# A change to a kernel

A Trainium2 kernel in raw Bass. Each change is traced through the code before it is run; then its result is given, and at the end why.

## The inputs

The reference program's inputs, by name, type and shape:

~~~text
L0_attn_x: float32 [4, 512, 128]
L0_attn_Wq: float32 [128, 128]
L0_attn_bq: float32 [128]
L0_attn_Wk: float32 [128, 128]
L0_attn_bk: float32 [128]
L0_attn_Wv: float32 [128, 128]
L0_attn_bv: float32 [128]
L0_attn_Wo: float32 [128, 128]
L0_attn_bo: float32 [128]
L0_ffn_W_r: float32 [128, 128]
L0_ffn_W_k: float32 [128, 128]
L0_ffn_W_v: float32 [128, 128]
L0_ffn_mu_r: float32 [128]
L0_ffn_mu_k: float32 [128]
L0_c: float32 [4, 128]
L0_wmod: float32 [128, 768]
~~~

## The kernel

This version passes the check below. Parts that the changes do not touch are left out, as marked.

~~~python
import struct
from contextlib import ExitStack
import concourse.bass as bass
from concourse import mybir
F32 = mybir.dt.float32
BF16 = mybir.dt.bfloat16
ACT = mybir.ActivationFunctionType
ALU = mybir.AluOpType
AX = mybir.AxisListType
P = 128
EPS = 1e-5
GATE_FLOOR = 0.25
MASKED = -1e30
ONES = struct.unpack("<f", struct.pack("<I", 0x3F803F80))[0]
def adaln_block(nc, x, Wq, bq, Wk, bk, Wv, bv, Wo, bo, W_r, W_k, W_v, mu_r, mu_k, c, wmod, out):
    B, S, E = x.shape
    D = 8
    NT = S // P
    BLK = 64
    NB = S // BLK
    REACH = P // BLK
    WIN = 2 * REACH + 1
    PAIRS = E // D // 2
    GP = 4
    NG = PAIRS // GP
    NGROUPS = B * NG
    STEPS = NGROUPS * NB
    PARTS = 3
    PRODUCTS = [(0, 0), (0, 1), (0, 2), (1, 0), (1, 1), (2, 0)]
    MAX_ROW = len(PRODUCTS)
    VW = 32
    RING = 4
    LAG = 1
    UNITS = GP * NB // 2
    WARM = 20, 7, 5, 42
    WARM_BETWEEN = 2
    WARM_ROWS = 6
    OPENING = UNITS - 1
    CAUGHT_UP = [[(UNITS - 1, UNITS), (UNITS + 1,)], [(UNITS + 2,), (UNITS + 3,)], [(UNITS + 6,), (UNITS + 7,)]]
    BETWEEN = UNITS + 4, UNITS + 5
    EXTRA = 12, 13
    ORDER = {(False, False, False): (3, 2), (False, False, True): (1, 2), (False, True, False): (3, 1), (False, True, True): (2, 0),
             (True, False, False): (2, 2), (True, False, True): (1, 2), (True, True, False): (3, 1), (True, True, True): (1, 2)}
    assert E == P and S % P == 0 and NG * GP == PAIRS and GP * VW == P
    STATS, DEVIATION, NORMAL, NORMAL_END, TURN, Q, K, V, Q_END, K_END = range(10)
    PREPARE_AT = {2: [9, 11, 12, 13, 14, 15, 17, 19, 16, 18], 3: [15, 16, 19, 20, 22, 23, 25, 32, 24, 27]}
    (COLUMNS, SPREAD, SIZE, FLOOR, SPREAD_END, SIZE_END, FLOOR_END, BIAS, TURN_WEIGHTS, GATED, FOLD, FOLD_END) = range(12)
    GATES_AT = [2, 3, 4, 5, 6, 7, 8, 9, 9, 10, 28, 30]
    (OUT_TURN, OUT, STATS2, DEVIATION2, NORMAL2, NORMAL2_END, TURN2, DIFFERENCE, MIX_GATE, MIX_KEY, GATE, KEY, SQUARE,
     VALUE, SUM) = range(15)
    FINISH_AT = {0: [20, 21, 22, 23, 26, 27, 28, 29, 30, 31, 31, 33, 33, 35, 36],
                 1: [36, 38, 39, 40, 41, 42, 44, 45, 46, 47, 47, 49, 49, 52, 53],
                 2: [51, 53, 54, 54, 55, 55, 57, 58, 58, 58, 60, 61, 61, 63, 64]}
    MOVES_AT = {1: [(5, Q, 1), (6, K, 1), (7, Q_END, 1), (9, K_END, 1)],
                2: [(15, Q, 0), (17, Q_END, 0), (18, K, 0), (19, K_END, 0), (20, Q, 1), (21, Q_END, 1), (22, K, 1), (23, K_END, 1)],
                3: [(24, Q, 0), (26, Q_END, 0), (27, K, 0), (28, K_END, 0), (29, Q, 1), (30, Q_END, 1), (31, K, 1), (32, K_END, 1)]}
    COPIES_AT = {2: 10, 3: 11}
    ROWS_FROM = 3 * P
    HALF = NT // 2
    FINISHES = [(0, 0, NT), (1, 0, NT), (2, 0, NT), (3, 0, HALF), (3, HALF, NT)]
    HURRIED = B - 2
    TAIL = [(3, OUT_TURN), (3, OUT), (4, OUT_TURN), (3, STATS2), (3, DEVIATION2), (4, OUT), (4, STATS2), (4, DEVIATION2),
            (3, NORMAL2), (3, TURN2), (4, NORMAL2), (3, GATE), (4, TURN2), (3, KEY), (3, SQUARE), (4, GATE), (4, KEY),
            (4, SQUARE), (3, VALUE), (3, SUM), (4, VALUE), (4, SUM)]
    WARM_END = {(4, OUT): 14, (3, TURN2): 4}
    TILES_TO = [NT, 2 * NT, 3 * NT, 3 * NT + HALF, 4 * NT]
    ctx = ExitStack()
    with ctx:
        def sb(name, shape, dt=F32):
            return ctx.enter_context(nc.sbuf_tensor(name, shape, dt))
        def sem(name):
            return ctx.enter_context(nc.semaphore(name))
        pe, dve, act, pool, sp = nc.tensor, nc.vector, nc.scalar, nc.gpsimd, nc.sync
        xt = sb("xt", [P, B * NT, E])
        w_in = sb("w_in", [P, 7, E])
        wqk = sb("wqk", [P, 2, E])
        wT = sb("wT", [P, 7, E])
        wo_gated = sb("wo_gated", [P, B, E])
# ... lines 79 to 86 left out
        siluT = sb("siluT", [P, B])
        modT = sb("modT", [P, 4, B])
        g_sign = sb("g_sign", [P, 2, B * E])
        gates = sb("gates", [P, B, 2, E])
# ... lines 91 to 94 left out
        band = sb("band", [P, 4, BLK], BF16)
        minus_half = sb("minus_half", [P, NT])
        fills = sb("fills", [P, 2])
        zero_col, ones_col = fills[:, 0:1], fills[:, 1:2]
        warm = sb("warm", [P, 1])
        stats = sb("stats", [P, 2, NT, 6])
# ... lines 101 to 121 left out
        h2 = sb("h2", [P, 1 + S])
# ... lines 123 to 128 left out
        ps = ctx.enter_context(nc.psum_tensor("ps", [P, 4, 2, 512], F32))
        ps_sum = ps[:, 3, 1, :]
# ... lines 131 to 137 left out
        MIX, SMALL, COPIES = 4 * 16, 5 * 16, 4 * 16
        MOVES = len(PRODUCTS) * 16
        OUTS = len(FINISHES) * 16
        slot_full = [sem(f"slot_full{n}") for n in range(4)]
        PLACE = {}
# ... lines 143 to 164 left out
        def full(*key):
            slot, bank, count = PLACE[key]
            return slot_full[slot], count
        def bank_of(*key):
            slot, bank, count = PLACE[key]
            return ps[:, slot, bank, :]
        def slot_of(*key):
            return ps[:, PLACE[key][0], :, :]
        def window(i):
            lo, hi = max(i - REACH, 0), min(i + REACH + 1, NB)
            return lo, hi, BLK * (lo - i + REACH), BLK * (hi - i + REACH)
        def group(n):
            return divmod(n, NG)
        def max_units(s, half):
            if s < len(CAUGHT_UP):
                return list(CAUGHT_UP[s][half])
            first = UNITS + 4 + 2 * (s - 1) + half + sum(s > extra for extra in EXTRA)
            return [u for u in range(first, first + 1 + (half and s in EXTRA)) if u < NGROUPS * UNITS]
        def split_at(s):
            return [(n, h) for n in range(1, NGROUPS) for h in range(2) if s == NB * (n - 1) + 3 + 4 * h - ((n, h) > (2, 0))]
        def turned_at(s, half):
            return [] if half else split_at(s - 1)
        def opening_at(q):
            return {2: [TURN], 5: [V], 12: [Q]}.get(q, [])
        def preparing_at(s):
            return [(1, stage) for at, stage in enumerate((K, Q_END, K_END)) if s == at] + [(b, stage) for b, steps in PREPARE_AT.items() for stage, at in enumerate(steps) if s == at]
        def moving_at(s):
            return [(b, stage, g) for b, moves in MOVES_AT.items() for at, stage, g in moves if s == at]
        def gating_at(s):
            return [stage for stage, at in enumerate(GATES_AT) if s == at]
        def finishing_at(s):
            return [(f, stage) for f, steps in FINISH_AT.items() for stage, at in enumerate(steps) if s == at]
        def passing_at(s):
            return bool({stage for b, stage in preparing_at(s) if b > 1} & {TURN, Q, K, V} or normalised_at(s)
                        or set(gating_at(s)) & {COLUMNS, SPREAD, SPREAD_END, TURN_WEIGHTS}
                        or {stage for f, stage in finishing_at(s)} & {OUT_TURN, OUT, TURN2, GATE, KEY, VALUE})
        def order_at(s):
            if s % NB == LAG or not max_units(s, 1):
                return 3, 2
            return ORDER[tuple(passing_at(t) for t in (s - 1, s, s + 1))]
        def normalised_at(s):
            found = [(n, 0, NT) for n in range(NGROUPS - 1) if s == NB * (n + 1) + 2 + (n == NGROUPS - 2)]
            return found + [(NGROUPS - 1, 0, HALF)] * (s == STEPS - 1)
        def ended_at(s):
            n, i = divmod(s, NB)
            if n == NGROUPS - 1 and i == NB // 2 - 1 + REACH:
                return [(n, 0, HALF)]
            return [(n, HALF if n == NGROUPS - 1 else 0, NT)] * (i == NB - 1)
        FULL_HIGH = slice(1, WIN, WIN - 2), slice(0, 3, 2)
        LOW_HIGH = slice(0, WIN, WIN - 1), slice(1, 3)
        LOW_FULL = slice(0, WIN - 1, WIN - 2), slice(1, 4, 2)
        LOW, HIGH = (slice(0, 1), slice(1, 2)), (slice(WIN - 1, WIN), slice(2, 3))
        def edges(i):
            return HIGH if i < REACH else LOW if i >= NB - REACH else LOW_HIGH
        def words(t):
            return t.rearrange("p a s -> p (a s)").bitcast(F32)
        def first_norm(b):
            if b == 1:
                return mean_var1[:, :, :], rstd1[:, :], xn1[:, :, :]
            return mean_var[:, 0, :, :], rstd[:, 0, :], xn[:, 0, :, :]
        def pe_program():
# ... lines 226 to 234 left out
            def unit(*key):
                slot = units[0] % 3
                units[0] += 1
                return ps[:, slot, :, :], place(key, slot, (0, 1))
            def bank(*key, at=(3, 0), roomy=False):
                slot, n = divmod(spare[0] % 6, 2) if roomy else at
                spare[0] += roomy
                return ps[:, slot, n, :], place(key, slot, (n,))
            def keep_warm(times, to):
                for t in range(times):
                    pe.transpose(to[:, 0:P], identF[:, :], identF[:, :])
            def turn_first(b, at=(3, 0)):
                pe.wait_ge(xn_set, NT * (b + 1))
                to, filled = bank("xnT", b, at=at)
                for t in range(NT):
                    e = pe.transpose(to[:, t * P:(t + 1) * P], first_norm(b)[2][:, t, :], identF[:, :])
                e.then_inc(filled)
            def project(b, k, at=(3, 0)):
                if k == 0:
                    pe.wait_ge(hT_set, b + 1)
                    if b == 0:
                        pe.wait_ge(wqk_set, 2)
                to, filled = bank("qk", b, k, at=at)
                pe.matmul(to, wqk[:, k, :], hT[:, b % 2, :], start=True, stop=True).then_inc(filled)
            def project_v(b, at=(3, 0)):
                if b == 0:
                    pe.wait_ge(v_w_in, 16)
                to, filled = bank("v", b, at=at)
                for i in range(NB):
                    for m in range(2):
                        e = pe.matmul(to[BLK * m:BLK * (m + 1), BLK * i:BLK * (i + 1)], hT[:, b % 2, BLK * i:BLK * (i + 1)],
                                      w_in[:, 2, :].rearrange("c (p m d) -> c m p d", m=2, d=D)[:, m, :, :],
                                      start=True, stop=True)
                e.then_inc(filled)
            def prepare(b, stage):
                if stage == TURN:
                    turn_first(b)
                elif stage in (Q, K):
                    project(b, stage - Q, at=(3, 1) if (b, stage) == (1, K) else (3, 0))
                elif stage == V:
                    project_v(b)
            def masked_in_place(to, m, half, masks):
                where, kinds = masks
                wide = to[BLK * half:BLK * (half + 1), m, 0:WIN * BLK].rearrange("p (w s) -> p w s", w=WIN)
                half_rows = slice(BLK * m, BLK * (m + 1))
                pe.matmul(wide[:, where, :], identB[half_rows, half_rows], band[half_rows, kinds, :], start=True, stop=False,
                          skip_group_check=True)
# ... lines 282 to 310 left out
            def turn_maxima(n, h, to):
                pe.wait_ge(parts_set, 2 * n + h + 1)
                return pe.transpose(to[0:2 * PARTS * GP * NB // 4, 0:P // 2].bitcast(BF16),
                                    max_parts[:, h, :, :, :, :].rearrange("p i m c a -> p (i m c a)"), identB[:, :])
# ... lines 315 to 355 left out
            def normalise(n, t0, t1):
                pe.wait_ge(sums_out, n + 1 + (t0 > 0))
                to, filled = bank("sums", n, t0, roomy=t0 > 0)
                for t in range(t0, t1):
                    e = pe.transpose(to[:, t * P:(t + 1) * P], sums_T[:, n % 2, t * P:(t + 1) * P], identF[:, :])
                e.then_inc(filled)
            def gate(stage):
                if stage == COLUMNS:
                    pe.wait_ge(wmod_rest_in, 16)
                    to, filled = bank("mod2")
                    for k, j in enumerate((3, 4)):
                        e = pe.matmul(to[:, k * B:(k + 1) * B], wmod_sb[:, j * E:(j + 1) * E], siluT[:, :], start=True, stop=True)
                    e.then_inc(filled)
                elif stage in (SPREAD, SPREAD_END):
                    k = (stage - SPREAD) // (SPREAD_END - SPREAD)
                    to, filled = bank("gates", k)
                    for t in range(2):
                        b = 2 * k + t
                        e = pe.matmul(to[:, t * 2 * E:(t + 1) * 2 * E], siluT[:, b:b + 1].to_broadcast([P, P]),
                                      wmod_sb[:, :].rearrange("p (k e) -> p k e", k=6)[:, 2::3, :], start=True, stop=True)
                    e.then_inc(filled)
                elif stage == TURN_WEIGHTS:
                    pe.wait_ge(mix_in, MIX)
                    to, filled = bank("mixes")
                    for k in range(3):
                        e = pe.transpose(to[:, k * E:(k + 1) * E], w_in[:, 4 + k, :], identF[:, :])
                    e.then_inc(filled)
            def finish(f, stage):
                b, t0, t1 = FINISHES[f]
                if stage == OUT_TURN:
                    pe.wait_ge(o_set, NG * b + NG + (t0 > 0))
                    to, filled = bank("o", f, roomy=b == B - 1)
                    for t in range(t0, t1):
                        e = pe.transpose(to[:, t * P:(t + 1) * P], o_tok[:, t, :], identF[:, :])
                    e.then_inc(filled)
                elif stage == OUT:
                    pe.wait_ge(oT_set, f + 1)
                    if f == 0:
                        pe.wait_ge(gated_set, 2)
                    to, filled = bank("wo", f, roomy=b == B - 1)
                    for t in range(t0, t1):
                        e = pe.matmul(to[:, t * P:(t + 1) * P], o_T[:, t * P:(t + 1) * P], wo_gated[:, b, :],
                                      start=True, stop=True)
                    e.then_inc(filled)
                elif stage == TURN2:
                    pe.wait_ge(xn2_set, TILES_TO[f])
                    to, filled = bank("xn2T", f, roomy=b == B - 1)
                    for t in range(t0, t1):
                        e = pe.transpose(to[:, t * P:(t + 1) * P], xn[:, 1, t, :], identF[:, :])
                    e.then_inc(filled)
                elif stage == GATE:
                    pe.wait_ge(h2_set, f + 1)
                    if f == 0:
                        pe.wait_ge(wT_set, 3)
                    if b < B - 1:
                        pe.wait_ge(mixed_set, 2 * f + 1)
                    else:
                        pe.wait_ge(wT_set, 7)
                    to, filled = bank("r", f, roomy=b == B - 1)
                    for t in range(t0, t1):
                        if b < B - 1:
                            e = pe.matmul(to[:, t * P:(t + 1) * P], mixed[:, 0, t * P:(t + 1) * P], wT[:, 5, :],
                                          start=True, stop=True)
                        for before in range(2 if b == B - 1 else 0):
                            e = pe.matmul(to[:, t * P:(t + 1) * P], h2[:, 1 - before + t * P:1 - before + (t + 1) * P],
                                          wT[:, before, :], start=before == 0, stop=before == 1, skip_group_check=True)
                    e.then_inc(filled)
                elif stage == KEY:
                    if b < B - 1:
                        pe.wait_ge(mixed_set, 2 * f + 2)
                    to, filled = bank("k2", f, roomy=b == B - 1)
                    if b < B - 1:
                        e = pe.matmul(to, wT[:, 6, :], mixed[:, 1, :], start=True, stop=True)
                    for before in range(2 if b == B - 1 else 0):
                        e = pe.matmul(to[:, P * t0:P * t1], wT[:, 2 + before, :], h2[:, 1 - before + P * t0:1 - before + P * t1],
                                      start=before == 0, stop=before == 1)
                    e.then_inc(filled)
                elif stage == VALUE:
                    pe.wait_ge(sq_set, f + 1)
                    to, filled = bank("v2", f, roomy=b == B - 1)
                    for t in range(t0, t1):
                        e = pe.matmul(to[:, t * P:(t + 1) * P], k_sq[:, t * P:(t + 1) * P], wv_gated[:, b, :],
                                      start=True, stop=True)
                    e.then_inc(filled)
            pe.wait_ge(identF_set, 1)
            keep_warm(WARM[0], ps_sum)
            pe.wait_ge(silu_set, 1)
            to, filled = bank("c", at=(0, 0))
            pe.transpose(to[:, 0:B], c_tmp[:, 1, :], identF[0:B, 0:B]).then_inc(filled)
            keep_warm(WARM[1], ps_sum)
            pe.wait_ge(siluT_set, 1)
            pe.wait_ge(wmod_in, 16)
            to, filled = bank("mod", at=(0, 1))
            for k in range(2):
                e = pe.matmul(to[:, k * B:(k + 1) * B], wmod_sb[:, k * E:(k + 1) * E], siluT[:, :], start=True, stop=True)
            e.then_inc(filled)
            turn_first(0, at=(1, 1))
            pe.wait_ge(small_in, SMALL)
            pe.wait_ge(turned_set, 1)
            to, filled = bank("cols", at=(1, 0))
            pe.transpose(to[:, 0:2], rows_turned[:, :], identF[0:2, 0:2])
            pe.transpose(to[:, 8:13], rows[:, :], identF[0:5, 0:5]).then_inc(filled)
            keep_warm(WARM[2], ps_sum)
            project(0, 0, at=(2, 0))
            project(0, 1, at=(2, 1))
            project_v(0, at=(3, 1))
            keep_warm(WARM[3], ps[:, 3, 0, :])
            def passing(s):
                for b, stage in preparing_at(s):
                    if b > 1:
                        prepare(b, stage)
                for stage in gating_at(s):
                    gate(stage)
                for f, stage in finishing_at(s):
                    finish(f, stage)
                for n, t0, t1 in normalised_at(s):
                    normalise(n, t0, t1)
            def first_rows(h):
                to, filled = bank("rows", 0, h)
                turn_maxima(0, h, to[:, ROWS_FROM:]).then_inc(filled)
# ... lines 476 to 481 left out
            prepare(1, K)
            for s in range(STEPS + LAG):
                if s == REACH:
                    for q in BETWEEN:
                        max_scores(q)
                    pe.wait_ge(rows_out, 2)
                    keep_warm(WARM_ROWS, ps[:, 3, 0, :])
                sums_behind, passing_behind = order_at(s)
                for unit_of_step in range(4):
# ... lines 491 to 507 left out
        def act_program():
            def modulated(b):
                if b == 0:
                    act.wait_ge(modT_set, 2)
                elif b >= 2:
                    act.wait_ge(*full("v", b - 2))
                act.wait_ge(*full("xnT", b))
                act.activation(hT[:, b % 2, :], bank_of("xnT", b), ACT.Identity, bias=modT[:, 0, b:b + 1],
                               scale=modT[:, 1, b:b + 1]).then_inc(hT_set)
            def split_first(b, k):
                if k == 0 and b == 0:
# ... lines 519 to 529 left out
                if b:
                    act.activation(qk32[:, k, :], made, ACT.Identity, bias=bias).then_inc(hi_set)
                act.activation(qk_parts_of[b % 2][:, k, 0, :], made, ACT.Identity, bias=bias).then_inc(hi_set)
            def split_second(b, k):
                act.wait_ge(rest_set, 2 * b + k + 1)
                act.copy(qk_parts_of[b % 2][:, k, 1, :], qk_rest[:, k, :]).then_inc(mid_set)
            def values(b):
                act.wait_ge(vals_set, 2 * (b + 1))
                act.wait_ge(*full("v", b))
                act.copy(vals[b][0:BLK, :, :, 0:D],
                         bank_of("v", b)[0:BLK, :].rearrange("p (i h d) -> p i h d", i=NB, d=D)).then_inc(v0_set)
                if b < 2:
                    act.copy(vals[b][BLK:P, :, :, 16:16 + D],
                             bank_of("v", b)[BLK:P, :].rearrange("p (i h d) -> p i h d", i=NB, d=D)).then_inc(v1_set)
            def prepare(b, stage):
                if stage == TURN:
                    modulated(b)
                elif stage in (Q, K):
                    split_first(b, stage - Q)
                elif stage == V:
                    values(b)
                elif stage in (Q_END, K_END):
                    split_second(b, stage - Q_END)
            def move_maxima(n, h):
# ... lines 554 to 556 left out
                act.wait_ge(*full("rows", n, h))
                act.copy(max_rows[:, h, :], bank_of("rows", n, h)[0:2 * PARTS * GP * NB // 4, ROWS_FROM:ROWS_FROM + P // 2].bitcast(BF16)).then_inc(rows_out)
            def exp_scores(s, half):
                lo, hi, c0, c1 = window(s % NB)
# ... lines 561 to 563 left out
                act.activation(probs[:, s % RING, half::2, c0:c1], slot_of("exp", s, half)[:, :, c0:c1], ACT.Exp).then_inc(probs_set)
            def sums(n, t0, t1, s):
                if n >= 2:
                    act.wait_ge(*full("sums", n - 2, 0))
                act.wait_ge(pv_done, s + 1)
                act.copy(sums_T[:, n % 2, P * t0:P * t1], ps_sum[:, P * t0:P * t1]).then_inc(sums_out)
            def gate(stage):
                if stage == TURN_WEIGHTS:
                    act.wait_ge(cols_set, 5)
                    act.wait_ge(*full("mixes"))
                    act.copy(wT[:, 4, :], bank_of("mixes")[:, 2 * E:3 * E]).then_inc(wT_set)
                    for k in range(2):
                        act.copy(wT[:, 5 + k, :], bank_of("mixes")[:, k * E:(k + 1) * E]).then_inc(wT_set)
                elif stage in (FOLD, FOLD_END):
                    k = (stage - FOLD) // (FOLD_END - FOLD)
                    act.wait_ge(wT_set, 3)
                    for before in range(2):
                        act.activation(wT[:, 2 * k + before, :], wT[:, 5 + k, :], ACT.Identity,
                                       scale=cols[:, 3 + k + 2 * before:4 + k + 2 * before]).then_inc(wT_set)
            def finish(f, stage):
                b, t0, t1 = FINISHES[f]
                ts, columns = slice(t0, t1), slice(P * t0, P * t1)
                before = min(f - 1, 2)
                if stage == OUT_TURN:
                    if f:
                        act.wait_ge(*full("wo", before))
                    act.wait_ge(*full("o", f))
                    act.activation(o_T[:, columns], bank_of("o", f)[:, columns], ACT.Identity, bias=cols[:, 2:3],
                                   scale=2.0).then_inc(oT_set)
                elif stage == TURN2:
                    if f == 0:
                        act.wait_ge(h2_zero, 1)
                        act.wait_ge(mod2_set, 2)
                    else:
                        act.wait_ge(mixed_set, 2 * min(f, B - 1))
                    act.wait_ge(*full("xn2T", f))
                    act.activation(h2[:, 1 + P * t0:1 + P * t1], bank_of("xn2T", f)[:, columns], ACT.Identity,
                                   bias=modT[:, 2, b:b + 1], scale=modT[:, 3, b:b + 1]).then_inc(h2_set)
                elif stage == GATE:
                    if f:
                        act.wait_ge(y_set, before + 1)
                    act.wait_ge(*full("r", f))
                    act.activation(gate_r[:, ts, :].rearrange("p t e -> p (t e)"), bank_of("r", f)[:, columns], ACT.Tanh,
                                   scale=0.5).then_inc(r_set)
                elif stage == KEY:
                    if f:
                        act.wait_ge(x2_set, before + 1)
                    act.wait_ge(*full("k2", f))
                    act.activation(k_relu[:, columns], bank_of("k2", f)[:, columns], ACT.Relu).then_inc(relu_set)
                elif stage == SQUARE:
                    if f:
                        act.wait_ge(*full("v2", before))
                    act.wait_ge(relu_set, f + 1)
                    act.square(k_sq[:, columns], k_relu[:, columns]).then_inc(sq_set)
# ... lines 618 to 640 left out
            for s in range(STEPS + LAG + 1):
                if s == STEPS - NB + LAG:
                    sums(NGROUPS - 2, 0, NT, s - LAG - 1)
                if s < STEPS:
                    exp_scores(s, 0)
                if s == 1:
                    move_maxima(0, 1)
                    place_maxima(act, 0, 1)
                for n, h in turned_at(s, 0):
                    move_maxima(n, h)
                for n, t0, t1 in ended_at(s - LAG - 1) if s > LAG else []:
                    if t1 == NT and n != NGROUPS - 2:
                        sums(n, t0, t1, s - LAG - 1)
                if s < STEPS:
                    exp_scores(s, 1)
                for n, h in turned_at(s, 1):
# ... lines 657 to 661 left out
                for f, stage in finishing_at(s):
                    finish(f, stage)
            for f, stage in TAIL:
                finish(f, stage)
        def dve_program():
            steps = [0]
            def step(instruction):
                instruction.then_inc(dve_steps)
                steps[0] += 1
            def deviation(source, at, u, mv, made):
                for t, tile in zip(at, source):
                    step(dve.bn_stats(stats[:, u, t, :], xt[:, tile, :]))
                dve.wait_ge(dve_steps, steps[0])
                for t in at:
                    dve.bn_aggr(mv[:, t, :], stats[:, u, t, :]).then_inc(made)
            def first_deviation(b, t0, t1):
                if t0 == 0:
                    dve.wait_ge(x_in[b], 16)
                    if b >= 2:
                        dve.wait_ge(rstd_set, b)
                        dve.wait_ge(xn_set, NT * b)
                mv, rs, to = first_norm(b)
                deviation(range(NT * b + t0, NT * b + t1), range(t0, t1), 0, mv, var_set)
            def normal(tiles, at, mv, rs, to, made):
                for t, tile in zip(at, tiles):
                    dve.tensor_scalar(to[:, t, :], xt[:, tile, :], mv[:, t, 0:1], rs[:, t:t + 1],
                                      ALU.subtract, ALU.mult).then_inc(made)
            def first_normal(b):
                dve.wait_ge(rstd_set, b + 1)
                mv, rs, to = first_norm(b)
                normal(range(NT * b, NT * (b + 1)), range(NT), mv, rs, to, xn_set)
            def rest_of(k):
                dve.wait_ge(hi_set, k + 1)
                dve.scalar_tensor_tensor(qk_rest[:, k, :], bank_of("qk", 0, k), cols[:, k:k + 1],
                                         qk_parts_of[0][:, k, 0, :], ALU.add, ALU.subtract).then_inc(rest_set)
            def low_of(k):
                dve.wait_ge(mid_set, k + 1)
                dve.tensor_tensor(qk_parts_of[0][:, k, 2, :], qk_rest[:, k, :], qk_parts_of[0][:, k, 1, :],
                                  ALU.subtract).then_inc(lo_set)
            def values(b):
                dve.wait_ge(v0_set, b + 1)
                dve.tensor_copy(vals[b][BLK:P, :, :, 16:16 + D],
                                bank_of("v", b)[BLK:P, :].rearrange("p (i h d) -> p i h d", i=NB, d=D)).then_inc(v1_set)
            def prepare(b, stage):
                if stage in (STATS, DEVIATION):
                    first_deviation(b, HALF * (stage - STATS), HALF * (stage - STATS + 1))
            def maxima(q):
                n, u = divmod(q, UNITS)
# ... lines 710 to 717 left out
                dve.tensor_reduce(neg_max[:, n % 2, h, blk, :, pp], slot_of("max", q)[:, :, BLK * w0:BLK * (w1 + 1)], AX.X,
                                  ALU.max, negate=True).then_inc(neg_max_set)
            def sums(n, t0, t1, s):
                dve.wait_ge(*full("sums", n - 2, 0))
                dve.wait_ge(pv_done, s + 1)
                dve.tensor_copy(sums_T[:, n % 2, P * t0:P * t1], ps_sum[:, P * t0:P * t1]).then_inc(sums_out)
            def normalise(n, t0, t1):
                b, g = group(n)
                ts, nt = slice(t0, t1), t1 - t0
                if n and g == 0:
                    dve.wait_ge(*full("o", b - 1))
                dve.wait_ge(*full("sums", n, t0))
                turned = bank_of("sums", n, t0)[:, P * t0:P * t1].rearrange("p (t h w) -> p t h w", t=nt, w=16)
                step(dve.reciprocal(inv[:, n % 2, ts, :], turned[:, :, :, D]))
                dve.wait_ge(dve_steps, steps[0])
                dst = o_tok[:, ts, :].rearrange("p t (g h d) -> p t g h d", g=NG, d=D)[:, :, g, :, :]
                dve.tensor_tensor(dst, turned[:, :, :, 0:D],
                                  inv[:, n % 2, ts, :].unsqueeze(3).to_broadcast([P, nt, 2 * GP, D]), ALU.mult).then_inc(o_set)
            def gate(stage):
                if stage == COLUMNS:
                    dve.wait_ge(*full("mod2"))
                    made = bank_of("mod2")[:, 0:2 * B].rearrange("p (k b) -> p k b", k=2)
                    dve.tensor_copy(modT[:, 2:3, :], made[:, 0:1, :]).then_inc(mod2_set)
                    dve.tensor_scalar(modT[:, 3:4, :], made[:, 1:2, :], 1.0, None, ALU.add).then_inc(mod2_set)
                elif stage in (SPREAD, SPREAD_END):
                    k = (stage - SPREAD) // (SPREAD_END - SPREAD)
                    dve.wait_ge(*full("gates", k))
                    dve.tensor_scalar(g_sign[:, k, :], bank_of("gates", k), 0.0, 0.5, ALU.is_ge, ALU.subtract).then_inc(g_set)
                elif stage in (SIZE, SIZE_END):
                    k = (stage - SIZE) // (SIZE_END - SIZE)
                    dve.wait_ge(g_set, 2 * k + 1)
                    dve.scalar_tensor_tensor(g_size[:, k, :], g_sign[:, k, :], 2.0, bank_of("gates", k), ALU.mult, ALU.mult).then_inc(g_set)
                elif stage in (FLOOR, FLOOR_END):
                    k = (stage - FLOOR) // (FLOOR_END - FLOOR)
                    dve.wait_ge(g_set, 2 * k + 2)
                    dve.scalar_tensor_tensor(g_size[:, k, :], g_size[:, k, :], GATE_FLOOR, g_sign[:, k, :], ALU.max, ALU.mult).then_inc(gates_set)
            def finish(f, stage):
                b, t0, t1 = FINISHES[f]
                ts, columns = slice(t0, t1), slice(P * t0, P * t1)
                hurried, before = b >= HURRIED, min(f - 1, 2)
                xb = xt[:, NT * b + t0:NT * b + t1, :]
                if stage == OUT:
                    dve.wait_ge(biased, b + 1)
                    dve.wait_ge(*full("wo", f))
                    dve.tensor_tensor(xb, bank_of("wo", f)[:, columns].rearrange("p (t e) -> p t e", e=E), xb,
                                      ALU.add).then_inc(x1_set)
                elif stage == STATS2:
                    if f:
                        dve.wait_ge(rstd2_set, before + 1)
                        dve.wait_ge(xn2_set, TILES_TO[before])
                    dve.wait_ge(x1_set, f + 1)
                    end = t1 if hurried else HALF
                    deviation(range(NT * b + t0, NT * b + end), range(t0, end), 1, mean_var[:, 1, :, :], var2_set)
                elif stage == DEVIATION2 and not hurried:
                    deviation(range(NT * b + HALF, NT * b + t1), range(HALF, t1), 1, mean_var[:, 1, :, :], var2_set)
                elif stage == NORMAL2 and hurried:
                    dve.wait_ge(*full("xn2T", before))
                    dve.wait_ge(rstd2_set, f + 1)
                    normal(range(NT * b + t0, NT * b + t1), range(t0, t1), mean_var[:, 1, :, :], rstd[:, 1, :], xn[:, 1, :, :], xn2_set)
                elif stage == DIFFERENCE and b < B - 1:
                    if f:
                        dve.wait_ge(*full("v2", f - 1))
                    dve.wait_ge(h2_set, f + 1)
                    dve.tensor_tensor(h2_diff[:, :], h2[:, 0:S], h2[:, 1:1 + S], ALU.subtract).then_inc(diff_set)
                elif stage in (MIX_GATE, MIX_KEY) and b < B - 1:
                    k = stage - MIX_GATE
                    if f:
                        dve.wait_ge(*full("k2", f - 1))
                    dve.wait_ge(diff_set, f + 1)
                    dve.scalar_tensor_tensor(mixed[:, k, :], h2_diff[:, :], cols[:, 5 + k:6 + k], h2[:, 1:1 + S],
                                             ALU.mult, ALU.add).then_inc(mixed_set)
                elif stage == VALUE:
                    if f:
                        dve.wait_ge(x2_set, before + 1)
                    dve.wait_ge(*full("v2", f))
                    dve.scalar_tensor_tensor(y2[:, ts, :].rearrange("p t e -> p (t e)"),
                                             gate_r[:, ts, :].rearrange("p t e -> p (t e)"), 1.0, bank_of("v2", f)[:, columns],
                                             ALU.add, ALU.mult).then_inc(y_set)
                elif stage == SUM and hurried:
                    dve.wait_ge(y_set, f + 1)
                    dve.tensor_tensor(xb, xb, y2[:, ts, :], ALU.add).then_inc(x2_set)
            dve.memset(h2[:, 0:1], 0.0).then_inc(h2_zero)
            first_deviation(0, 0, NT)
            dve.wait_ge(c_tanh, 1)
            dve.scalar_tensor_tensor(c_tmp[:, 1, :], c_tmp[:, 0, :], 1.0, c_sb[:, :], ALU.add, ALU.mult).then_inc(silu_set)
            first_normal(0)
            dve.wait_ge(*full("c"))
            dve.tensor_scalar(siluT[:, :], bank_of("c")[:, 0:B], 0.5, None, ALU.mult).then_inc(siluT_set)
            dve.wait_ge(qk_w_in, 32)
            for k, scale in enumerate((D ** -0.5, 1.0)):
                dve.tensor_scalar(wqk[:, k, :].rearrange("c (a d p) -> c a d p", a=P // (GP * D), d=D),
                                  w_in[:, k, :].rearrange("c (a p d) -> c a d p", p=GP, d=D), scale, None,
                                  ALU.mult).then_inc(wqk_set)
            dve.wait_ge(*full("mod"))
            dve.tensor_copy(modT[:, 0, :], bank_of("mod")[:, 0:B]).then_inc(modT_set)
            dve.tensor_scalar(modT[:, 1, :], bank_of("mod")[:, B:2 * B], 1.0, None, ALU.add).then_inc(modT_set)
            dve.wait_ge(*full("cols"))
            dve.tensor_scalar(cols[:, 0:1], bank_of("cols")[:, 0:1], D ** -0.5, None, ALU.mult).then_inc(cols_set)
            dve.tensor_copy(cols[:, 1:2], bank_of("cols")[:, 1:2]).then_inc(cols_set)
            dve.tensor_scalar(cols[:, 2:3], bank_of("cols")[:, 10:11], 2.0, None, ALU.mult).then_inc(cols_set)
            dve.tensor_copy(cols[:, 3:5], bank_of("cols")[:, 11:13]).then_inc(cols_set)
            dve.tensor_scalar(cols[:, 5:7], bank_of("cols")[:, 11:13], -1.0, 1.0, ALU.mult, ALU.add).then_inc(cols_set)
            first_deviation(1, 0, NT)
            dve.wait_ge(identF_set, 1)
            dve.tensor_copy(identB[:, :], identF[:, :]).then_inc(identB_set)
            dve.wait_ge(cols_set, 2)
            rest_of(0)
            rest_of(1)
            low_of(0)
            low_of(1)
            first_normal(1)
            for q in range(OPENING):
                maxima(q)
                for stage in opening_at(q):
                    prepare(1, stage)
            for s in range(STEPS + LAG):
                for q in BETWEEN if s == REACH else ():
                    maxima(q)
                for q in max_units(s, 0):
                    maxima(q)
                for b, stage in preparing_at(s):
                    prepare(b, stage)
                for stage in gating_at(s):
                    gate(stage)
                for f, stage in finishing_at(s):
                    finish(f, stage)
                for n, t0, t1 in ended_at(s - LAG - 1) if s > LAG else []:
                    if t1 < NT:
                        sums(n, t0, t1, s - LAG - 1)
                for n, t0, t1 in normalised_at(s):
                    normalise(n, t0, t1)
                for q in max_units(s, 1):
                    maxima(q)
                for b, stage in preparing_at(s):
                    if stage == V:
                        values(b)
            normalise(NGROUPS - 1, HALF, NT)
            for f, stage in TAIL:
                finish(f, stage)
        def pool_program():
            steps = [0]
            def step(instruction):
                instruction.then_inc(pool_steps)
                steps[0] += 1
            def inverse_deviation(to, variance, made):
                step(pool.tensor_scalar(to, variance, EPS, None, ALU.add))
                pool.wait_ge(pool_steps, steps[0])
                pool.tensor_tensor(to, to, minus_half[:, 0:to.shape[1]], ALU.pow).then_inc(made)
            def normal(u, b, t0, t1, made):
                for t in range(t0, t1):
                    pool.tensor_scalar(xn[:, u, t, :], xt[:, NT * b + t, :], mean_var[:, u, t, 0:1], rstd[:, u, t:t + 1],
                                       ALU.subtract, ALU.mult).then_inc(made)
            def rest_of(b, k):
                pool.wait_ge(hi_set, 4 * b + 2 * k)
                pool.tensor_tensor(qk_rest[:, k, :], qk32[:, k, :], qk_parts_of[b % 2][:, k, 0, :],
                                   ALU.subtract).then_inc(rest_set)
            def low_of(b, k):
                pool.wait_ge(mid_set, 2 * b + k + 1)
                pool.tensor_tensor(qk_parts_of[b % 2][:, k, 2, :], qk_rest[:, k, :], qk_parts_of[b % 2][:, k, 1, :],
                                   ALU.subtract).then_inc(lo_set)
            def first_inverse(b):
                pool.wait_ge(var_set, NT * (b + 1))
                mv, rs, to = first_norm(b)
                inverse_deviation(rs, mv[:, :, 1], rstd_set)
            def prepare(b, stage):
                if stage == DEVIATION:
                    first_inverse(b)
                elif stage == NORMAL:
                    pool.wait_ge(rstd_set, b + 1)
                    pool.wait_ge(*full("xnT", 0 if b == 2 else b - 1))
                    normal(0, b, 0, HALF, xn_set)
                elif stage == NORMAL_END:
                    normal(0, b, HALF, NT, xn_set)
                elif stage in (Q, K):
                    rest_of(b, stage - Q)
                elif stage in (Q_END, K_END):
                    low_of(b, stage - Q_END)
            def split_maxima(n, h):
# ... lines 896 to 899 left out
                pool.wait_ge(neg_max_set, UNITS * n + UNITS // 2 * (h + 1))
                step(pool.tensor_copy(parts[0], nm))
                pool.wait_ge(pool_steps, steps[0])
                step(pool.tensor_tensor(rest, nm, parts[0], ALU.subtract))
                pool.wait_ge(pool_steps, steps[0])
                step(pool.tensor_copy(parts[1], rest))
                pool.wait_ge(pool_steps, steps[0])
                pool.tensor_tensor(parts[2], rest, parts[1], ALU.subtract).then_inc(parts_set)
            def clear_vals(b):
# ... lines 909 to 918 left out
            def gate(stage):
                if stage == BIAS:
                    pool.wait_ge(bo_in, 16)
                    pool.wait_ge(gates_set, 2)
                    pool.tensor_scalar(bo_rows[:, :], bo_rows[:, :], 2.0, None, ALU.mult).then_inc(gates_set)
                    pool.wait_ge(gates_set, 3)
                    pool.tensor_tensor(bo_gated[:, :, :], gates[:, :, 0, :], bo_rows[:, :].unsqueeze(1).to_broadcast([P, B, E]),
                                       ALU.mult).then_inc(bo_set)
                elif stage == GATED:
                    pool.wait_ge(wT_set, 1)
                    pool.wait_ge(mix_in, MIX)
                    pool.tensor_tensor(wo_gated[:, :, :], gates[:, :, 0, :], w_in[:, 3, :].unsqueeze(1).to_broadcast([P, B, E]),
                                       ALU.mult).then_inc(gated_set)
                    pool.tensor_tensor(wv_gated[:, :, :], gates[:, :, 1, :], wT[:, 4, :].unsqueeze(1).to_broadcast([P, B, E]),
                                       ALU.mult).then_inc(gated_set)
            def add_bias(b):
                xb = xt[:, NT * b:NT * (b + 1), :]
                pool.wait_ge(xn_set, NT * (b + 1))
                pool.wait_ge(bo_set, 1)
                pool.tensor_tensor(xb, xb, bo_gated[:, b, :].unsqueeze(1).to_broadcast([P, NT, E]), ALU.add).then_inc(biased)
            def finish(f, stage):
                b, t0, t1 = FINISHES[f]
                hurried, before = b >= HURRIED, min(f - 1, 2)
                xb = xt[:, NT * b:NT * (b + 1), :]
                if stage == OUT_TURN and b < B - 1:
                    add_bias(b)
                elif stage == DEVIATION2:
                    if f:
                        pool.wait_ge(xn2_set, TILES_TO[before])
                    pool.wait_ge(var2_set, TILES_TO[f])
                    inverse_deviation(rstd[:, 1, t0:t1], mean_var[:, 1, t0:t1, 1], rstd2_set)
                elif stage == NORMAL2 and not hurried:
                    pool.wait_ge(rstd2_set, f + 1)
                    if f:
                        pool.wait_ge(*full("xn2T", f - 1))
                    normal(1, b, 0, HALF, xn2_set)
                elif stage == NORMAL2_END and not hurried:
                    normal(1, b, HALF, NT, xn2_set)
                elif stage == SUM and not hurried:
                    pool.wait_ge(y_set, f + 1)
                    pool.tensor_tensor(xb, xb, y2[:, :, :], ALU.add).then_inc(x2_set)
            pool.memset(identF[:, :], 0.0).then_inc(zeroed)
            pool.memset(minus_half[:, :], -0.5).then_inc(half_set)
            pool.memset(fills[:, 0:1], 0.0).then_inc(half_set)
            pool.memset(fills[:, 1:2], ONES).then_inc(half_set)
# ... lines 964 to 1015 left out
        def moved(queue, to, b, g, r, k, part, arrived):
            queue.dma_start(to[r:P:D, GP * g:GP * (g + 1), :],
                            qk_parts_of[b % 2][BLK * g:BLK * (g + 1), k, part, :]).then_inc(arrived, 16)
# ... lines 1019 to 1032 left out
        def copy_constants(queue, b):
            for ops in (q_ops, k_ops):
                for r in range(MAX_ROW, D):
                    queue.dma_start(ops[b][r:P:D, :, :], ops[0][D - 1:P:D, :, :]).then_inc(copied_in[b], 16)
        def sp_program():
            def load_x(b):
                sp.dma_start(xt[:, NT * b:NT * (b + 1), :], x[b].rearrange("(t p) e -> p t e", p=P)).then_inc(x_in[b], 16)
# ... lines 1040 to 1050 left out
            def store(f):
                b, t0, t1 = FINISHES[f]
                sp.wait_ge(x2_set, f + 1)
                sp.dma_start(out[b].rearrange("(t p) e -> p t e", p=P)[:, t0:t1, :],
                             xt[:, NT * b + t0:NT * b + t1, :]).then_inc(out_done, 16)
# ... lines 1056 to 1098 left out
_INS = ['L0_attn_x', 'L0_attn_Wq', 'L0_attn_bq', 'L0_attn_Wk', 'L0_attn_bk', 'L0_attn_Wv', 'L0_attn_bv',
        'L0_attn_Wo', 'L0_attn_bo', 'L0_ffn_W_r', 'L0_ffn_W_k', 'L0_ffn_W_v', 'L0_ffn_mu_r', 'L0_ffn_mu_k',
        'L0_c', 'L0_wmod']
def kernel(**inputs):
# ... lines 1103 to 1108 left out
    for name in _INS:
        a = _np.ascontiguousarray(inputs[name])
        arrays[f"in_{name}_dram"] = a
        args.append(nc.dram_tensor(f"in_{name}_dram", a.shape, _mybir.dt.from_np(a.dtype), kind="ExternalInput").ap())
    shape = inputs['L0_attn_x'].shape
    args.append(nc.dram_tensor("out_0_dram", shape, _mybir.dt.float32, kind="ExternalOutput").ap())
# ... lines 1115 to 1118 left out
~~~

## The check

Each version is built for the chip and then run in the instruction-level simulator with its race detector on. The run must end, and the outputs must be finite and agree with the reference within bounds. A version can fail by a data race, a semaphore race, a deadlock, NaN or inf, wrong values, a read of memory that it has not written, or a refusal by the build. The simulator fills memory that was never written with NaN and refuses most reads of bytes that still belong to an earlier tile.

## Change 1, to the kernel above

~~~diff
--- before.py
+++ after.py
@@ -32,7 +32,7 @@
     RING = 4
     LAG = 1
     UNITS = GP * NB // 2
-    WARM = 20, 7, 5, 42
+    WARM = 8, 8, 7, 0, 44
     WARM_BETWEEN = 2
     WARM_ROWS = 6
     OPENING = UNITS - 1
@@ -50,7 +50,8 @@
      VALUE, SUM) = range(15)
     FINISH_AT = {0: [20, 21, 22, 23, 26, 27, 28, 29, 30, 31, 31, 33, 33, 35, 36],
                  1: [36, 38, 39, 40, 41, 42, 44, 45, 46, 47, 47, 49, 49, 52, 53],
-                 2: [51, 53, 54, 54, 55, 55, 57, 58, 58, 58, 60, 61, 61, 63, 64]}
+                 2: [51, 53, 54, 54, 55, 55, 57, 58, 58, 58, 60, 61, 61, 63, 64],
+                 3: [STEPS]}
     MOVES_AT = {1: [(5, Q, 1), (6, K, 1), (7, Q_END, 1), (9, K_END, 1)],
                 2: [(15, Q, 0), (17, Q_END, 0), (18, K, 0), (19, K_END, 0), (20, Q, 1), (21, Q_END, 1), (22, K, 1), (23, K_END, 1)],
                 3: [(24, Q, 0), (26, Q_END, 0), (27, K, 0), (28, K_END, 0), (29, Q, 1), (30, Q_END, 1), (31, K, 1), (32, K_END, 1)]}
@@ -59,10 +60,11 @@
     HALF = NT // 2
     FINISHES = [(0, 0, NT), (1, 0, NT), (2, 0, NT), (3, 0, HALF), (3, HALF, NT)]
     HURRIED = B - 2
-    TAIL = [(3, OUT_TURN), (3, OUT), (4, OUT_TURN), (3, STATS2), (3, DEVIATION2), (4, OUT), (4, STATS2), (4, DEVIATION2),
-            (3, NORMAL2), (3, TURN2), (4, NORMAL2), (3, GATE), (4, TURN2), (3, KEY), (3, SQUARE), (4, GATE), (4, KEY),
-            (4, SQUARE), (3, VALUE), (3, SUM), (4, VALUE), (4, SUM)]
+    TAIL = [(3, OUT), (4, OUT_TURN), (3, STATS2), (3, DEVIATION2), (4, OUT), (4, STATS2), (4, DEVIATION2), (3, NORMAL2),
+            (3, TURN2), (4, NORMAL2), (3, KEY), (4, TURN2), (3, SQUARE), (3, GATE), (4, KEY), (4, SQUARE), (3, VALUE),
+            (4, GATE), (3, SUM), (4, VALUE), (4, SUM)]
     WARM_END = {(4, OUT): 14, (3, TURN2): 4}
+    VARIANCES, VARIANCES2 = [1, 2, 4, 6], [2, 4, 5, 6, 7]
     TILES_TO = [NT, 2 * NT, 3 * NT, 3 * NT + HALF, 4 * NT]
     ctx = ExitStack()
     with ctx:
@@ -244,9 +246,12 @@
                 for t in range(times):
                     pe.transpose(to[:, 0:P], identF[:, :], identF[:, :])
             def turn_first(b, at=(3, 0)):
-                pe.wait_ge(xn_set, NT * (b + 1))
+                if b:
+                    pe.wait_ge(xn_set, NT * (b + 1))
                 to, filled = bank("xnT", b, at=at)
                 for t in range(NT):
+                    if b == 0:
+                        pe.wait_ge(xn_set, t + 1)
                     e = pe.transpose(to[:, t * P:(t + 1) * P], first_norm(b)[2][:, t, :], identF[:, :])
                 e.then_inc(filled)
             def project(b, k, at=(3, 0)):
@@ -449,17 +454,18 @@
             for k in range(2):
                 e = pe.matmul(to[:, k * B:(k + 1) * B], wmod_sb[:, k * E:(k + 1) * E], siluT[:, :], start=True, stop=True)
             e.then_inc(filled)
+            keep_warm(WARM[2], ps_sum)
             turn_first(0, at=(1, 1))
             pe.wait_ge(small_in, SMALL)
             pe.wait_ge(turned_set, 1)
             to, filled = bank("cols", at=(1, 0))
             pe.transpose(to[:, 0:2], rows_turned[:, :], identF[0:2, 0:2])
             pe.transpose(to[:, 8:13], rows[:, :], identF[0:5, 0:5]).then_inc(filled)
-            keep_warm(WARM[2], ps_sum)
+            keep_warm(WARM[3], ps_sum)
             project(0, 0, at=(2, 0))
             project(0, 1, at=(2, 1))
             project_v(0, at=(3, 1))
-            keep_warm(WARM[3], ps[:, 3, 0, :])
+            keep_warm(WARM[4], ps[:, 3, 0, :])
             def passing(s):
                 for b, stage in preparing_at(s):
                     if b > 1:
@@ -673,7 +679,10 @@
                     step(dve.bn_stats(stats[:, u, t, :], xt[:, tile, :]))
                 dve.wait_ge(dve_steps, steps[0])
                 for t in at:
-                    dve.bn_aggr(mv[:, t, :], stats[:, u, t, :]).then_inc(made)
+                    step(dve.bn_aggr(mv[:, t, :], stats[:, u, t, :]))
+                dve.wait_ge(dve_steps, steps[0])
+                variances = mv[:, at[0]:at[-1] + 1, 1]
+                dve.tensor_scalar(variances, variances, EPS, None, ALU.add).then_inc(made)
             def first_deviation(b, t0, t1):
                 if t0 == 0:
                     dve.wait_ge(x_in[b], 16)
@@ -797,20 +806,20 @@
                     dve.wait_ge(y_set, f + 1)
                     dve.tensor_tensor(xb, xb, y2[:, ts, :], ALU.add).then_inc(x2_set)
             dve.memset(h2[:, 0:1], 0.0).then_inc(h2_zero)
-            first_deviation(0, 0, NT)
             dve.wait_ge(c_tanh, 1)
             dve.scalar_tensor_tensor(c_tmp[:, 1, :], c_tmp[:, 0, :], 1.0, c_sb[:, :], ALU.add, ALU.mult).then_inc(silu_set)
-            first_normal(0)
+            first_deviation(0, 0, NT)
             dve.wait_ge(*full("c"))
             dve.tensor_scalar(siluT[:, :], bank_of("c")[:, 0:B], 0.5, None, ALU.mult).then_inc(siluT_set)
+            dve.wait_ge(*full("mod"))
+            dve.tensor_copy(modT[:, 0, :], bank_of("mod")[:, 0:B]).then_inc(modT_set)
+            dve.tensor_scalar(modT[:, 1, :], bank_of("mod")[:, B:2 * B], 1.0, None, ALU.add).then_inc(modT_set)
+            first_normal(0)
             dve.wait_ge(qk_w_in, 32)
             for k, scale in enumerate((D ** -0.5, 1.0)):
                 dve.tensor_scalar(wqk[:, k, :].rearrange("c (a d p) -> c a d p", a=P // (GP * D), d=D),
                                   w_in[:, k, :].rearrange("c (a p d) -> c a d p", p=GP, d=D), scale, None,
                                   ALU.mult).then_inc(wqk_set)
-            dve.wait_ge(*full("mod"))
-            dve.tensor_copy(modT[:, 0, :], bank_of("mod")[:, 0:B]).then_inc(modT_set)
-            dve.tensor_scalar(modT[:, 1, :], bank_of("mod")[:, B:2 * B], 1.0, None, ALU.add).then_inc(modT_set)
             dve.wait_ge(*full("cols"))
             dve.tensor_scalar(cols[:, 0:1], bank_of("cols")[:, 0:1], D ** -0.5, None, ALU.mult).then_inc(cols_set)
             dve.tensor_copy(cols[:, 1:2], bank_of("cols")[:, 1:2]).then_inc(cols_set)
@@ -841,9 +850,9 @@
                     gate(stage)
                 for f, stage in finishing_at(s):
                     finish(f, stage)
-                for n, t0, t1 in ended_at(s - LAG - 1) if s > LAG else []:
+                for n, t0, t1 in ended_at(s - LAG) if s >= LAG else []:
                     if t1 < NT:
-                        sums(n, t0, t1, s - LAG - 1)
+                        sums(n, t0, t1, s - LAG)
                 for n, t0, t1 in normalised_at(s):
                     normalise(n, t0, t1)
                 for q in max_units(s, 1):
@@ -851,8 +860,9 @@
                 for b, stage in preparing_at(s):
                     if stage == V:
                         values(b)
+            finish(*TAIL[0])
             normalise(NGROUPS - 1, HALF, NT)
-            for f, stage in TAIL:
+            for f, stage in TAIL[1:]:
                 finish(f, stage)
         def pool_program():
             steps = [0]
@@ -860,9 +870,7 @@
                 instruction.then_inc(pool_steps)
                 steps[0] += 1
             def inverse_deviation(to, variance, made):
-                step(pool.tensor_scalar(to, variance, EPS, None, ALU.add))
-                pool.wait_ge(pool_steps, steps[0])
-                pool.tensor_tensor(to, to, minus_half[:, 0:to.shape[1]], ALU.pow).then_inc(made)
+                pool.tensor_tensor(to, variance, minus_half[:, 0:to.shape[1]], ALU.pow).then_inc(made)
             def normal(u, b, t0, t1, made):
                 for t in range(t0, t1):
                     pool.tensor_scalar(xn[:, u, t, :], xt[:, NT * b + t, :], mean_var[:, u, t, 0:1], rstd[:, u, t:t + 1],
@@ -876,7 +884,7 @@
                 pool.tensor_tensor(qk_parts_of[b % 2][:, k, 2, :], qk_rest[:, k, :], qk_parts_of[b % 2][:, k, 1, :],
                                    ALU.subtract).then_inc(lo_set)
             def first_inverse(b):
-                pool.wait_ge(var_set, NT * (b + 1))
+                pool.wait_ge(var_set, VARIANCES[b])
                 mv, rs, to = first_norm(b)
                 inverse_deviation(rs, mv[:, :, 1], rstd_set)
             def prepare(b, stage):
@@ -945,7 +953,7 @@
                 elif stage == DEVIATION2:
                     if f:
                         pool.wait_ge(xn2_set, TILES_TO[before])
-                    pool.wait_ge(var2_set, TILES_TO[f])
+                    pool.wait_ge(var2_set, VARIANCES2[f])
                     inverse_deviation(rstd[:, 1, t0:t1], mean_var[:, 1, t0:t1, 1], rstd2_set)
                 elif stage == NORMAL2 and not hurried:
                     pool.wait_ge(rstd2_set, f + 1)
~~~

### Trace

1. The diff, hunk by hunk.
- `WARM` gains a fifth entry: 8, 8, 7, 0, 44.
- `FINISH_AT[3] = [STEPS]` places stage OUT_TURN of finish 3 at s = 64.
- `TAIL` drops (3, OUT_TURN) and moves (3, KEY) and (3, SQUARE) before (3, GATE), and (4, KEY) and (4, SQUARE) before (4, GATE). `VARIANCES` and `VARIANCES2` are new.
- `turn_first`: for b = 0, one wait on `xn_set` per tile.
- PE opening: a new `keep_warm(WARM[2])` before `turn_first`, later indices shifted.
- `deviation`: `bn_aggr` counted by `dve_steps`, then an in-place EPS add on the variances raises `made` once.
- DVE opening reordered: silu, first deviation, `siluT`, `modT`, first normal.
- DVE `sums` moved from s-LAG-1 to s-LAG. `finish(*TAIL[0])` comes before the last `normalise`.
- Pool: EPS add removed, with its wait on `pool_steps`; wait counts come from the new lists.

2. Sizes. B = 4, and the fixed schedules and `FINISHES` fit NT = 4 and HALF = 2. This gives NB = 8, PAIRS = 8, NG = 2, NGROUPS = 8, STEPS = 64. `STEPS` is defined before `FINISH_AT`, and `finishing_at(64)` yields (2, SUM) and then (3, OUT_TURN).

3. Variance counts. `var_set` now rises once per `deviation` call. Batches 0 and 1 make one call each: 1, 2. Batches 2 and 3 make two each: 4, 6. `VARIANCES = [1, 2, 4, 6]` matches. For `var2_set`, f = 0 and f = 1 are not hurried and make two calls each: 2, 4. Finishes 2, 3 and 4 make one each: 5, 6, 7. This matches `VARIANCES2`.

4. Is the in-place add ordered? `step(dve.bn_aggr(...))` raises `dve_steps` and `dve.wait_ge(dve_steps, steps[0])` follows, so the add reads landed values. Pool then waits for the increment attached to the add and computes `pow` straight from `variance`. The removed `pool_steps` wait guarded only the removed intermediate. The mean column is not written by the add, and its readers wait for `rstd_set` or `rstd2_set`, raised after Pool has passed the variance count.

5. Can the opening deadlock? DVE waits for `c_tanh`, raises `silu_set`, and after the statistics waits for "c". PE produces "c" from `silu_set` alone. DVE raises `siluT_set`; PE makes "mod" from it and `wmod_in`. DVE copies "mod" and then runs `first_normal(0)`, whose tiles PE awaits only after "mod". The tile waits are 1, 2, 3, 4 on `xn_set`, matching one increment per tile. There is no cycle.

6. DVE `sums` for (7, 0, 2). `ended_at(61)` returns it (n = 7, i = 5). It ran at s = 63 and now runs at s = 62. The argument is 61 both times, so the wait is still `pv_done >= 62`. `sums_T[:, 1, ...]` is protected by `full("sums", 5, 0)`. PE's weighted sums are left out; the semaphore conditions on this read are unchanged. DVE work placed ahead of it at s = 62 includes no finish stage, as `FINISH_AT[2]` has 61 and then 63, and `max_units(62, ...)` is past unit 127.

7. Finish 3, OUT_TURN at s = 64. PE waits for `o_set >= 3*2 + 2 = 8`. DVE's `normalise(7, 0, 2)` at s = 63 is the eighth increment. It reads `o_tok` tiles 0 and 1, while the last `normalise` writes tiles 2 and 3. ACT's stage runs at s = 64 before its last sums copy at s = 65, and PE's "o" does not need that copy. DVE's early (3, OUT) waits for `biased` 4 and "wo" 3. "wo" 3 rests on `oT_set` 4, not on the last DVE `normalise`. No cycle appears. The body of `place` is left out, so bank reuse waits are unseen.

8. The reordered tail. PE's GATE stage holds these lines:
`pe.wait_ge(h2_set, f + 1)` and, for the last batch, `pe.wait_ge(wT_set, 7)`.
PE's KEY stage has only `if b < B - 1: pe.wait_ge(mixed_set, 2 * f + 2)`. For b = 3 that is skipped. It then reads `h2[:, 1 - before + P * t0:1 - before + P * t1]` as moving operand. Which line now makes PE wait for `h2` of finish 3?

9. Old order for f = 3: TURN2, GATE, KEY. GATE waited for `h2_set >= 4`, which covered KEY behind it in PE's queue. New order: (3, TURN2), (4, NORMAL2), (3, KEY), (4, TURN2), (3, SQUARE), (3, GATE). On PE, between TURN2 and KEY, (4, NORMAL2) does nothing. TURN2 waits for `xn2_set >= 14` and issues two transposes with an increment. Warm transposes may follow (`WARM_END`), but these wait on nothing from ACT. KEY then takes its bank.

10. Could the bank wait supply the order? In the tail, after "o" 3 the roomy banks go to "wo" 3, the last sums, "o" 4, "wo" 4, "xn2T" 3 and then "k2" 3, assuming the last sums sit in that group. A cycle of six puts "k2" 3 at the bank of "o" 3. Its reader is ACT's o_T copy (`oT_set` 4), long before TURN2. If the sums stand elsewhere among these, the set of earlier occupants is the same. "xn2T" 3 is the immediately preceding roomy bank, a different one from "k2" 3, so even the unseen reuse wait has no reason to cover its ACT reader.

11. The writer: ACT TURN2 for f = 3 waits for `full("xn2T", 3)` and writes `h2[:, 1:257]`, then raises `h2_set` to 4. It can start only once PE's transposes finish, when PE is free to go on to KEY. PE's read of `h2` columns 0 to 255 and 1 to 256 therefore has no order against ACT's write. At that moment `h2` still holds batch 2's values. PE's own earlier `h2_set` wait was 3.

12. Finish 4 repeats it. Before (4, KEY) comes (3, GATE), which waits for `h2_set >= 4`, while the read of columns 255 to 512 needs 5. The `wT_set >= 7` wait also moves behind (3, KEY); no printed wait on KEY's path replaces it, though the writes at steps 28 and 30 are far earlier in time.

13. Weighing. The counts, the opening, the moved sums and the early OUT_TURN close on printed lines. The missing `h2_set` wait before (3, KEY) holds on every schedule. The stale contents are finite, so wrong values might also follow, but the detector should meet the unordered SBUF read and write on `h2` first. The forecast is a data race between PE's key matmul and ACT's activation into `h2`.

Verdict before the run: it fails with a data race (chance of passing: 4 in 100).

### Result

The version failed with a data race.

~~~text
RaceCondition: Single-core race (core 0)
WRITE(h2) without proper synchronization with prior op READ(h2) which is PE instruction #2653, but this WRITE is only synchronized with PE instructions through #2648.
Prior Instruction I-3218 :  PE Matmult wait:S[oT_set]>=4 out=[dt.float32@ps_set:[[4096, 128], [1, 256]]] in=[dt.float32@h2_set+1:[[513, 128], [1, 256]], dt.float32@wT_set+256:[[896, 128], [1, 128]]] start_tensor_calc=True stop_tensor_calc=False tile_size=(128, 128) tile_position=(0, 0) 
Current Instruction I-3797 : ACT Activation wait:S[slot_full2]>=89 out=[dt.float32@h2_set+1:[[513, 128], [1, 256]]] in=[dt.float32@ps_set+2560:[[4096, 128], [1, 256]], dt.float32@modT_set+11:[[16, 128], [1, 1]], dt.float32@modT_set+15:[[16, 128], [1, 1]], 0] func=ActivationFunctionType.Identity  update:S[h2_set]++1
~~~

## Trying a fix

Steps 9 and 11 found it: ACT's `h2` write is I-3797; PE's KEY read, I-3218, has only `oT_set>=4`. KEY needs `h2_set` and, per step 12, `wT_set`. GATE now also follows SQUARE, so DVE's VALUE reads `gate_r` unordered: it needs `r_set`.

~~~diff
--- before.py
+++ after.py
@@ -429,4 +429,7 @@
                     if b < B - 1:
                         pe.wait_ge(mixed_set, 2 * f + 2)
+                    else:
+                        pe.wait_ge(h2_set, f + 1)
+                        pe.wait_ge(wT_set, 7)
                     to, filled = bank("k2", f, roomy=b == B - 1)
                     if b < B - 1:
@@ -799,4 +802,5 @@
                     if f:
                         dve.wait_ge(x2_set, before + 1)
+                    dve.wait_ge(r_set, f + 1)
                     dve.wait_ge(*full("v2", f))
                     dve.scalar_tensor_tensor(y2[:, ts, :].rearrange("p t e -> p (t e)"),
~~~

KEY waits for `h2_set` 4 and 5 and for `wT_set` 7, so both operands are ordered. ACT raises `r_set` once per finish, so f + 1 is exact, and GATE needs at most `y_set` 3 in the tail, which leaves no cycle. The remaining risk is another reordered pair or a bank wait in the left-out lines, such as the body of `place`. The check should pass. Chance of passing: 88 in 100.

The patched version passed the check.

The run confirms the patched set; the patched version was not run on a chip. Neither `r_set` nor `wT_set` was tested alone. The patch cures the `h2` fault and keeps KEY ahead of GATE. "KEY needs `h2_set` and, per step 12, `wT_set`" is half false: `oT_set` 4 already ordered the `wT` writes. That `gate_r` was unordered rests partly on `place`, which is left out. The printed lines show no other place to mend.

## Why change 1 failed

The code and the message give the rule: a write of `h2` by ACT and a read of it by PE need a wait between them. In the passing kernel GATE stood before KEY in PE's queue, and its wait covered both. The change puts (3, KEY) before (3, GATE), and no other wait on KEY's path covers ACT's write.

A chip would meet the same race. The Trainium skill's architecture overview says that engines run independently and that unsynced access to the same memory is a real hazard (not run).

The trace in hindsight. The first forecast was right. Steps 8 to 11 decided it. Step 10's guess about the bank is borne out by the message's `oT_set>=4`; it had rested on the left-out `place`.

Step 12 is false in "columns 255 to 512": for f = 4 the reads are columns 256 to 511 and 257 to 512. Step 5 is false in "from `silu_set` alone": PE first passes `pe.wait_ge(identF_set, 1)`.

Step 12 is also false in "no printed wait on KEY's path replaces it": in (3, OUT) PE has passed `oT_set` 4, which ACT raises at s = 64, after the `wT` writes of steps 28 and 30 in its own in-order queue. Step 12's second `h2_set` fault is closed by the patched version. Step 13 is false in "close on printed lines": the moved sums rest on PE's left-out weighted sums, and the early OUT_TURN and OUT rest on the left-out `place` and on the left-out raise of `biased` to 4. The trace missed the `gate_r` read in DVE's VALUE. The failing run's message does not settle the moved sums or the opening; the patched version, which keeps both, passed.

To carry over. When stages of one engine's queue are reordered, list the waits each stage had inherited from the one before it, here GATE's `h2_set` and `wT_set` for KEY. Put back those that no other order gives: `h2_set` had to return, while `oT_set` already covered `wT`. Do the same for orders inherited across engines, here `gate_r` through "v2".
